# Attention block with shared and top-8 routed expert feed-forward layers

A Trainium2 kernel in raw Bass, and a series of changes to it. Each change is traced through the code, then its result is given.

The kernel walks four batches, each in 256 slots, and each slot handles one tile of the eight-tile ring `TB`. Between the tiles, `timetable(b)` places pieces of other work on the tensor, vector, scalar and sync engines: the rest of the previous batch (normalization, routing, shared feed-forward) and, in batch 0, the front of the later batches. `Pace` hands out the entries whose slot has come, and the pool engine computes reciprocal standard deviations and routing weights beside it. PSUM banks are handed over by the counters `full` and `empty`, SBUF buffers mostly by semaphores that their producers raise, and the routing buffers of the first three batches all lie at one place in `scr`. The rest of the last batch runs in tail programs, with the routed experts and then a loop over 16 output groups with a ring of 14 buffer pairs `yt`.

## The inputs

The reference program's inputs, by name, type and shape:

~~~text
L0_attn_hidden_states: float32 [4, 2048, 256]
L0_attn_Wq: float32 [256, 256]
L0_attn_bq: float32 [256]
L0_attn_Wk: float32 [256, 256]
L0_attn_bk: float32 [256]
L0_attn_Wv: float32 [256, 256]
L0_attn_bv: float32 [256]
L0_attn_Wproj: float32 [16, 256]
L0_attn_log_bandwidth: float32 [16]
L0_ffn_gate_w: float32 [256, 64]
L0_ffn_shared_gate_w: float32 [256, 1]
L0_ffn_shared_gate_up_w: float32 [256, 1024]
L0_ffn_shared_down_w: float32 [512, 256]
L0_ffn_expert_gate_up_w: float32 [64, 256, 256]
L0_ffn_expert_down_w: float32 [64, 128, 256]
~~~

## The kernel

This version passes the check below. Parts that the changes do not touch are left out, as marked.

~~~python
import itertools
import concourse.bass as bass
from concourse import mybir
from contextlib import ExitStack
fp32 = mybir.dt.float32
u32 = mybir.dt.uint32
i32 = mybir.dt.int32
ALU = mybir.AluOpType
ACT = mybir.ActivationFunctionType
AX = mybir.AxisListType
NB, NT, C, H, D = 4, 2048, 256, 16, 16
KB = NT // 128
NE, CAP, TOPK = 64, 128, 8
NI, NS = 128, 512
TOK = NB * NT
NTILE = TOK // 128
NZB = 6
NTB = 8
VW = KB * C + 16
SLOTS = 256
WEIGHTS = {"fst": 10, "fn": 7, "xT": 7, "v": 7, "z": 8, "zT": 3, "cst": 10, "cn": 7, "xst": 10, "hn": 7, "hT": 7, "lg": 4,
           "rm": 15, "re": 8, "sc": 14, "sm": 9, "gu": 7, "dn": 8}
def own_tiles():
    own, ahead = set(), 0
    for b in range(NB):
        _, dv, ac, _ = timetable(b)
        beside = [0] * (SLOTS + 1)
        for e in dv:
            beside[min(e[0], SLOTS)] += WEIGHTS[e[1]]
        for e in ac:
            beside[min(e[0], SLOTS)] -= 5
        for n in range(SLOTS):
            q, i = 4 * b + n // 64, n % 64
            ahead += 7 - beside[n] - (11 if q and 1 <= i < 7 else 0)
            if ahead > 15 and 4 <= i < 60:
                own.add(256 * b + n)
                ahead -= 43
            ahead = max(ahead, -60)
    return own
def view(a, offset, dims):
    return bass.AP(a.tensor, a.offset + offset, [list(a.ap[0])] + [list(d) for d in dims])
def rows_at(blk):
    return 8 + 12 * blk
def rest_at(blk):
    return 60 + 48 * blk
def front_at(f, blk):
    return 2 + 86 * (f - 1) + 10 * blk
def z_at(f, tt):
    return front_at(f, 3) + 20 + 2 * tt
def timetable(b):
    pe, dv, ac, sy = [], [], [], []
    if b:
        p = b - 1
        for k in range(4):
            r = rows_at(k)
            sy += [(r - 4, "a", p, k), (r + 13, "x1", p, k)]
            dv += [(r, "cst", p, k, 0), (r + 1, "cst", p, k, 1), (r + 5, "cn", p, k, 0), (r + 6, "cn", p, k, 1)]
            r = rest_at(k)
            sy += [(r - 2, "xl", p, k), (r + 9, "h", p, k), (r + 31, "cum", p, k), (r + 35, "w2", p, k), (r + 50, "y", p, k)]
            dv += [(r, "xst", p, k, 0), (r + 1, "xst", p, k, 1), (r + 5, "hn", p, k, 0), (r + 6, "hn", p, k, 1),
                   (r + 12, "hT", p, k), (r + 20, "lg", p, k), (r + 21, "rm", p, k), (r + 23, "re", p, k),
                   (r + 28, "sc", p, k), (r + 31, "sm", p, k)]
            ac += [(r + 15, "hT", p, k), (r + 28, "ex", p, k)]
            pe += [(r + 8, "hT", p, k, 0), (r + 9, "hT", p, k, 1), (r + 15, "lg", p, k, 0), (r + 16, "lg", p, k, 1),
                   (r + 24, "mT", p, k)]
            for m in range(4):
                for up in range(2):
                    pe += [(r + 17 + 6 * m + 3 * up, "gu", p, k, m, up)]
                ac += [(r + 23 + 6 * m, "gu", p, k, m)]
                dv += [(r + 24 + 6 * m, "gu", p, k, m)]
            for i in range(2):
                pe += [(r + 42 + 3 * i, "dn", p, k, i)]
                dv += [(r + 46 + 3 * i, "dn", p, k, i)]
    for f in range(1, NB if b == 0 else 0):
        for k in range(4):
            r = front_at(f, k)
            sy += [(r - 3, "x", f, k)]
            dv += [(r - 1, "fst", f, k, 0), (r, "fst", f, k, 1), (r + 3, "fn", f, k, 0), (r + 4, "fn", f, k, 1), (r + 9, "xT", f, k, 0), (r + 9, "xT", f, k, 1)]
            pe += [(r + 5, "xT", f, k, 0), (r + 6, "xT", f, k, 1)]
            for i in range(2):
                pe += [(r + 10 + 2 * i, "v", f, k, i)]
                dv += [(r + 14 + 2 * i, "v", f, k, i)]
                sy += [(r + 15 + 2 * i, "vs", f, k, i)]
        for tt in range(16):
            pe += [(z_at(f, tt), "z", f, tt)]
            sy += [(z_at(f, tt) - 5, "ml", f, tt)]
        r = z_at(f, 15)
        dv += [(r + 6, "z", f), (r + 13, "zT", f)]
        pe += [(r + 7, "zT", f)]
        sy += [(r + 14, "zq", f)]
    if b + 1 < NB:
        sy += [(204 + 4 * kb, "vl", b + 1, kb) for kb in range(KB)]
    for n in range(NZB, NB * H):
        if (n - NZB) // H == b:
            s = 64 * ((n - NZB) % H // 4) + 61 + (n - NZB) % 4
            sy += [(s, "zb", n)]
    if b == 0:
        sy += [(12 + 12 * i, "zero", i) for i in range(NTILE // 4 + 4)]
    key = lambda e: e[0]
    return sorted(pe, key=key), sorted(dv, key=key), sorted(ac, key=key), sorted(sy, key=key)
def bank_uses():
    use, fills = {}, [0] * 8
    def take(unit, k):
        use[unit] = (k, fills[k])
        fills[k] += 1
# ... lines 106 to 133 left out
def fused_units():
    return [("M", p, hh, cc, tq) for tq in range(4) for p in range(2) for hh in range(2) for cc in range(2)]
def front0_order():
    m = fused_units()
    x = [[("xT", 0, k, 0), ("xT", 0, k, 1)] for k in range(4)]
    o = m[0:12] + x[0] + m[12:16] + x[1] + m[16:22] + x[2] + m[22:28] + x[3] + m[28:32]
    return o + [("bias",), ("z", 0), ("v", 0, 0, 0), ("v", 0, 0, 1), ("zT", 0)] + [("v", 0, k, i) for k in range(1, 4) for i in range(2)]
def gate_units(b, k):
    return [("gu", b, k, m, up) for m in range(4) for up in range(2)]
def tail_first():
    b = NB - 1
    o = [("hT", b, 0, 0), ("hT", b, 0, 1), ("hT", b, 1, 0), ("hT", b, 1, 1), ("lg", b, 0)]
    o += [("hT", b, 2, 0), ("hT", b, 2, 1), ("lg", b, 1), ("hT", b, 3, 0), ("hT", b, 3, 1), ("lg", b, 2), ("lg", b, 3)]
    g = gate_units(b, 0)
    o += g[0:4] + [("mT", b, 0)] + g[4:6] + [("mT", b, 1)] + g[6:8] + [("mT", b, 2)]
    return o + [("mT", b, 3), ("dn", b, 0, 0), ("dn", b, 0, 1)]
def tail_shared():
    b = NB - 1
    o = []
    for k in range(1, 4):
        o += gate_units(b, k) + [("dn", b, k, 0), ("dn", b, k, 1)]
    return o
def shared_in_step(n):
    o = tail_shared()
    return o[n // 2:n // 2 + 1] if n >= 0 and n % 2 == 0 else []
def slots_in_step(n):
    if n % 8 == 3 and n // 8 + 2 < 8:
        return n // 8 + 2
    return None
def tail_order():
    o = tail_first() + [("fs", 0, 0), ("fs", 0, 1), ("fs", 1, 0), ("fs", 1, 1)]
    for n in range(-1, NE + 1):
        g = slots_in_step(n)
        if g is not None:
            o += [("fs", g, 0), ("fs", g, 1)]
        o += shared_in_step(n)
    return o
class Pace:
    def __init__(self, entries):
        self.entries, self.at = entries, 0
    def due(self, slot):
        o = []
        while self.at < len(self.entries) and self.entries[self.at][0] <= slot:
            o.append(self.entries[self.at][1:])
            self.at += 1
        return o
class Count:
    def __init__(self):
        self.n = 0
    def up(self, k=1):
        self.n += k
        return self.n
def build(nc, x, Wq, bq, Wk, bk, WvT, bv, WpT, lbw, gates_w, sgu_w, sdn_w, egu_w, edn_w, out):
    with ExitStack() as ctx:
        pe, act, dve, pool, sp = nc.tensor, nc.scalar, nc.vector, nc.gpsimd, nc.sync
        def sb(name, shape, dt=fp32):
            return ctx.enter_context(nc.sbuf_tensor(name, shape, dt))
        def dram(name, shape):
            return nc.dram_tensor(name, shape, fp32, kind="Internal").ap()
        def sem(name):
            return ctx.enter_context(nc.semaphore(name))
        ZQ = dram("zq_rows", (NB, H, H, 128))
        VD = dram("v_rows", (TOK, C))
        MD = dram("fused_w", (16, 128, 1024))
        XH = dram("h_rows", (TOK + 128, C + NE))
        X1 = dram("x1_rows", (TOK, C))
        Y = [dram(f"y_rows{i}", (TOK + 128, C)) for i in range(2)]
        CUM = dram("cum_rows", (NE, NTILE, 128))
        TB = sb("TB", [128, NTB * NT])
        ZB = sb("ZB", [128, NZB * NT])
        V = sb("V", [128, VW])
        ctxn = sb("ctxn", [128, KB, C])
        scr = sb("scr", [128, 4608])
        XF = sb("XF", [128, 2, NT])
# ... lines 208 to 212 left out
        bqc = sb("bqc", [128, 2])
        bkc = sb("bkc", [128, 2])
        ident = sb("ident", [128, 128])
        bw = sb("bw", [128, 4, H + 1])
        bb = bw[:, 0, :]
        bt = bw[:, 1:4, :]
        kz = sb("kz", [128, 2, C])
        ib = sb("ib", [128, H + 1])
        nib = sb("nib", [128, H])
        qb = sb("qb", [128, 2])
        nzk = [sb(f"nzk{i}", [128, C]) for i in range(NB)]
        mhalf = sb("mhalf", [128, 4])
        st6 = [sb(f"st6{i}", [128, 4, 6]) for i in range(5)]
        mv = [sb(f"mv{i}", [128, 4, 2]) for i in range(5)]
        ve = [sb(f"ve{i}", [128, 4]) for i in range(5)]
        rs = [sb(f"rs{i}", [128, 4]) for i in range(5)]
        zero = sb("zero", [128, 256])
        sg = sb("sg", [128, KB])
        carry = sb("carry", [NE, 1])
        scol = sb("scol", [128, 1])
        scoli = sb("scoli", [128, 1], i32)
        ps = [ctx.enter_context(nc.psum_tensor(f"ps{i}", [128, 512], fp32)) for i in range(8)]
        full = [sem(f"full{k}") for k in range(8)]
        empty = [sem(f"empty{k}") for k in range(8)]
        use, _ = bank_uses()
# ... lines 238 to 246 left out
        q_w, q_wv, q_ffw, q_zero = sem("q_w"), sem("q_wv"), sem("q_ffw"), sem("q_zero")
        s_bd, s_const, s_zero, s_pad, s_sp, s_b = (sem(n) for n in ("s_bd", "s_const", "s_zero", "s_pad", "s_sp", "s_b"))
        s_v, s_p, s_a = sem("s_v"), sem("s_p"), sem("s_a")
        s_fmv, s_frs, s_fn = sem("s_fmv"), sem("s_frs"), sem("s_fn")
        s_cmv, s_crs, s_cn = sem("s_cmv"), sem("s_crs"), sem("s_cn")
        s_xmv, s_xrs, s_h = sem("s_xmv"), sem("s_xrs"), sem("s_h")
        s_omv, s_ors = sem("s_omv"), sem("s_ors")
        s_xs = sem("s_xs")
        q_x = [sem(f"q_x{i}") for i in range(4)]
        q_a = [sem(f"q_a{i}") for i in range(4)]
        q_x1 = [sem(f"q_x1{i}") for i in range(4)]
        q_h = [sem(f"q_h{i}") for i in range(4)]
        q_zq, q_y, q_zy = sem("q_zq"), sem("q_y"), sem("q_zy")
        s_e, s_ex, s_w0, s_sm, s_wn = sem("s_e"), sem("s_ex"), sem("s_w0"), sem("s_sm"), sem("s_wn")
        q_cum = [sem(f"q_cum{i}") for i in range(4)]
        q_w2 = [sem(f"q_w2{i}") for i in range(4)]
        xT_v = x.rearrange("b (k i p) c -> b k p i c", p=128, i=4)
        VDv = VD.rearrange("(n i p) c -> n p i c", p=128, i=4)
        X1v = X1.rearrange("(n i p) c -> n p i c", p=128, i=4)
        XHv = XH[0:TOK, :].rearrange("(n i p) c -> n p i c", p=128, i=4)
        Yv = [y_[0:TOK, :].rearrange("(n i p) c -> n p i c", p=128, i=4) for y_ in Y]
        outv = out.rearrange("b (k i p) c -> (b k) p i c", p=128, i=4)
        T0, S0 = TB[:, 0:1], scr[:, 0:1]
        X0 = XF[:, 0, 0:1]
        vst = view(S0, 3072, [[C, 2], [1, C]])
        zqs = view(S0, 3584, [[1, 256]])
# ... lines 273 to 276 left out
        BD = view(Z0, 0, [[128, 16], [1, 128]])
        BDsum = view(Z0, 2048, [[1, 128]])
        wqk = [view(Z0, 4096 + 512 * p, [[C, 2], [1, C]]) for p in range(2)]
        def fused_of(tt):
            return view(T0, 1024 * tt, [[512, 2], [1, 512]])
        def fused_piece(unit):
            _, p, hh, cc, tq = unit
            return view(T0, 4096 * tq + 512 * cc + 256 * p + 128 * hh, [[1024, 4], [1, 128]])
        def mbuf(t):
            return view(S0, 1024 * (t % 3), [[512, 2], [1, 512]])
        def x_in(b, k):
            if b == 0:
                return view(ctxn[:, 0, 0:1], 1024 * k, [[512, 2], [256, 2], [1, 256]])
            return view(X0, 512 * k, [[NT, 2], [256, 2], [1, 256]])
        def xT_of(b, k):
            return XF[:, :, 512 * k:512 * k + 512]
        def logits(b, k):
            return view(S0, 260 * k if b == last else 3392, [[NE + 1, 4], [1, NE + 1]])
        def rows4(a):
            return [a[:, i, :] for i in range(4)]
        def x_rows(b, k):
            return [x_in(b, k)[:, i // 2, i % 2, :] for i in range(4)]
        last = NB - 1
        def x_of(b, k):
            return view(T0, 1024 * k, [[256, 4], [1, 256]]) if b == last else view(S0, 1024 * (k % 2), [[256, 4], [1, 256]])
        def x1_of(b, k):
            return x_of(b, k) if b == last else view(S0, 0, [[256, 4], [1, 256]])
        def h_of(b, k):
            return view(T0, 4096 + 1024 * k, [[256, 4], [1, 256]]) if b == last else view(S0, 1024, [[256, 4], [1, 256]])
        def hT_of(b, k):
            return XF[:, :, 512 * k:512 * k + 512] if b == last else view(X0, 1024 * (k % 2), [[512, 2], [1, 512]])
        def before_hT(b, k):
            if b == last:
                return "dn", b - 1, 3, 1
            if k > 1:
                return "gu", b, k - 2, 3, 1
            return ("gu", b - 1, k + 2, 3, 1) if b else ("z", last)
        def act_of(b):
            return view(T0, 4096, [[512, 4], [1, 512]]) if b == last else view(X0, 2048, [[512, 4], [1, 512]])
        def y_of(b, k):
            return view(T0, 1024 * k, [[256, 4], [1, 256]]) if b == last else view(S0, 1024, [[256, 4], [1, 256]])
        def routing(b, k):
            base, o = (T0, 8192 + 1344 * k) if b == last else (S0, 2048)
            b64 = (TB if b == last else scr)[0:NE, 0:1]
            return (view(base, o, [[64, 4], [1, 64]]), view(base, o + 256, [[64, 4], [1, 64]]),
                    view(base, o + 512, [[65, 4], [1, 65]]), view(base, o + 772, [[8, 4], [1, 8]]),
                    view(base, o + 804, [[1, 4]]), view(base, o + 808, [[1, 4]]), view(b64, o + 812, [[1, 512]]))
        def distances(n):
            if n in own:
                return s_dist, sum(i in own for i in range(n + 1))
            return s_abs, sum(i not in own for i in range(n + 1))
        def row_used(o):
            tiles = [256 * (o // H) + 64 * (o % H // 4) + 4 * kb + o % 4 for kb in range(KB)]
            ends = [[n for n in tiles if (n in own) == e][-1:] for e in (False, True)]
            return [distances(n[0]) for n in ends if n]
        def piece_done(t):
            f, tt = t // 16 + 1, t % 16
            if tt == 15:
                k, m = use["z", f]
                return full[k], m + 1
            return s_zm, 15 * (f - 1) + tt + 1
        def tile_used(n):
            if n % 64 == 63:
                k, m = use["q", n // 64, 3]
                return full[k], m + 1
            return s_used, n + 1 - n // 64
        def tile(e):
            return TB[:, (e % NTB) * NT:(e % NTB + 1) * NT]
        def zrow(n):
            return ZB[:, (n % NZB) * NT:(n % NZB + 1) * NT]
        CS = view(ctxn[:, 0, 0:1], 0, [[128, 32], [1, 128]])
# ... lines 348 to 357 left out
        GC = view(E0, 3008, [[128, 4], [1, 128]])
        t2_ = view(E0, 3520, [[128, 4], [1, 128]])
        order = [32 * (g % 2) + 8 * (g // 2) + i for g in range(8) for i in range(8)]
        NX = 6
        AHEAD = NX - 2
        wplace = [view(S0, 1040 + 768 * i, [[1, 768]]) for i in range(4)] + [view(T0, 14720 + 768 * i, [[1, 768]]) for i in range(2)]
        wplace += [view(T0, 6144 + 768 * i, [[1, 768]]) for i in range(2)] + [view(T0, 8192 + 768 * i, [[1, 768]]) for i in range(6)]
        NW = len(wplace)
# ... lines 366 to 372 left out
        WX = 8192
# ... lines 374 to 382 left out
        x1s += [rows4(view(wsdn[:, 0, 0:1], 0, [[256, 4], [1, 256]]))]
        x1s += [rows4(view(E0, 1024 * i, [[256, 4], [1, 256]])) for i in range(4)]
        def chain_of(n):
            return n % 2
        def added_before(n):
            return sum(chain_of(i) == chain_of(n) for i in range(n))
        NF = 5
        NG = NTILE // 4
        NX1 = 9
        NY = 14
        AHEAD_Y = 9
        q_f = [sem(f"q_f{i}") for i in range(NG)]
        q_o, q_o2 = sem("q_o"), sem("q_o2")
        s_fs, s_nm, s_fa, s_fo = sem("s_fs"), sem("s_nm"), sem("s_fa"), sem("s_fo")
        yt = [[view(a_, o + 1024 * c, [[256, 4], [1, 256]]) for c in range(2)]
              for a_, o in [(T0, 2048 * i) for i in range(2, 8)] + [(a_, 2048 * i) for a_ in (S0, V[:, 0:1], ctxn[:, 0, 0:1], X0)
                                                                 for i in range(2)]]
        nm = [view(bw[:, 0, 0:1], 4 * i, [[1, 4]]) for i in range(NG)]
        def fetched(n):
            return 48 if n >= NX1 else 32
        def sync_program():
            for k in range(4):
                for i in range(2):
                    sp.dma_start(x_in(0, k)[:, i], xT_v[0, k][:, 2 * i:2 * i + 2, :]).then_inc(q_x[k], 16)
            sp.wait_ge(s_bd, 1)
# ... lines 408 to 432 left out
        def sync_stage(what, b, k=0, i=0):
# ... lines 434 to 497 left out
            elif what == "cum":
                kk, m = use["mT", b, k]
                sp.wait_ge(empty[kk], m + 1)
                sp.dma_start(CUM[:, 16 * b + 4 * k:16 * b + 4 * k + 4, :].rearrange("e i t -> e (i t)"),
                             routing(b, k)[6]).then_inc(q_cum[k], 16)
            elif what == "w2":
                sp.wait_ge(s_wn, 4 * b + k + 1)
                sp.dma_start(XHv[4 * b + k][:, :, C:C + NE], routing(b, k)[0]).then_inc(q_w2[k], 16)
            elif what == "y":
                kk, m = use["dn", b, k, 1]
                sp.wait_ge(empty[kk], m + 1)
                sp.dma_start(Yv[0][4 * b + k], y_of(b, k)).then_inc(q_y, 16)
        def sync_expert(n):
            s = n % NW
            if n >= NW:
                k, m = use["ed", n - NW]
                sp.wait_ge(full[k], m + 1)
            sp.dma_start(wgu[s], egu_w[order[n]].rearrange("(k p) f -> p k f", p=128)).then_inc(q_ew[s], 16)
            sp.dma_start(wdn[s], edn_w[order[n]]).then_inc(q_ew[s], 16)
        def sync_x1(n, done):
            if n == 8:
                for i in range(4):
                    sp.dma_start(x1s[n][i], X1v[n][:, i, :]).then_inc(done, 16)
            else:
                r = x1s[n][0]
                sp.dma_start(view(r, 0, [[256, 4], [1, 256]]), X1v[n]).then_inc(done, 16)
        def sync_cum(h, i, j):
            sp.dma_start(CS[64 * h + i:64 * h + j],
                         CUM[32 * h:32 * h + 32, i:j].rearrange("e i t -> i e t")).then_inc(q_cs, 16)
        def sync_tail():
            b = last
            for k in range(4):
                sync_stage("a", b, k)
# ... lines 531 to 547 left out
            for k in range(4):
                sp.wait_ge(q_x1[k], 64)
                sp.wait_ge(q_h[k], 64)
                for c in range(2):
                    kk, mm = use["hT", b, k, c]
                    sp.wait_ge(full[kk], mm + 1)
            for n in range(6, 8):
                sync_expert(n)
            for k in range(5):
                if k < 4:
                    sync_stage("cum", b, k)
                if k:
                    sp.wait_ge(q_cum[k - 1], 64)
                    for h in range(2):
                        sync_cum(h, 44 + 4 * k, 48 + 4 * k)
            for k in range(4):
                sync_stage("w2", b, k)
            for k in range(4):
                sp.wait_ge(q_w2[k], 64)
            for n in range(8, NW):
                sync_expert(n)
            for n in range(2, NE - NW + 2):
                sync_expert(n + NW - 2)
            for c in range(2):
                sp.wait_ge(q_sc[c], 16 * sum(chain_of(i) == c for i in range(NE)))
            k, m = use["dn", b, 3, 1]
            sp.wait_ge(full[k], m + 1)
            for n in range(AHEAD_Y):
                sync_load(n)
            for n in range(NG):
                sp.wait_ge(s_fo, n + 1)
                sp.dma_start(outv[n], yt[n % NY][0]).then_inc(q_o2 if n < NG - NY else q_o, 16)
                if n + AHEAD_Y < NG:
                    sync_load(n + AHEAD_Y)
            sp.wait_ge(q_o2, 16 * (NG - NY))
            sp.wait_ge(q_o, 16 * NY)
            sp.wait_ge(q_zero, 48)
        def sync_load(n):
            if n == NY:
                sp.wait_ge(q_o2, 16 * (NG - NY))
            for c in range(2):
                sp.dma_start(yt[n % NY][c], Yv[c][n]).then_inc(q_f[n], 16)
            if n >= NX1:
                sync_x1(n, q_f[n])
        def flip(unit, src4, c):
            k, m = use[unit]
            for i in range(4):
                ins = pe.transpose(ps[k][:, 128 * i:128 * i + 128], src4[i][:, 128 * c:128 * c + 128], ident[:, :])
            ins.then_inc(full[k], 1)
        def tensor_stage(what, b, k=0, i=0, up=0):
            unit = {"gu": (what, b, k, i, up), "zT": (what, b), "lg": (what, b, k), "mT": (what, b, k),
                    "z": (what, b)}.get(what, (what, b, k, i))
            bank, m = use[unit]
            if m and (what != "z" or k == 0) and (what != "lg" or i == 0):
                pe.wait_ge(empty[bank], m)
            if what == "xT":
                pe.wait_ge(s_fn, 4 * b + k + 1)
                if b == 0 and k == 0:
                    pe.wait_ge(s_const, 2)
                flip(unit, x_rows(b, k), i)
            elif what == "v":
# ... lines 609 to 638 left out
            elif what == "zT":
# ... lines 640 to 643 left out
                ins.then_inc(full[bank], 1)
            elif what == "hT":
                pe.wait_ge(s_h, 4 * b + k + 1)
                flip(unit, rows4(h_of(b, k)), i)
            elif what == "lg":
                for c in range(2):
                    kk, mm = use["hT", b, k, c]
                    pe.wait_ge(empty[kk], mm + 1)
                pe.wait_ge(q_ffw, 48)
# ... lines 653 to 658 left out
            elif what == "mT":
                pe.wait_ge(s_e, 4 * b + k + 1)
                M4 = routing(b, k)[1]
                for t in range(4):
                    ins = pe.transpose(ps[bank][0:NE, 128 * t:128 * t + 128], M4[:, t, :], ident[:, :])
# ... lines 664 to 681 left out
        def tensor_quad_out(q, t):
            kk, mm = use["q", q, t]
            k, m = use["qt", q, t]
            pe.wait_ge(empty[kk], mm + 1)
            if m:
                pe.wait_ge(empty[k], m)
            for i in range(4):
                ins = pe.transpose(ps[k][:, 128 * i:128 * i + 128], cT[t % 2][:, 128 * i:128 * i + 128], ident[:, :])
            ins.then_inc(full[k], 1)
        def tensor_fused(unit):
            k, m = use[unit]
            _, p, hh, cc, tq = unit
            if m:
                pe.wait_ge(empty[k], m)
            pe.wait_ge(q_w, 224)
            pe.matmul(ps[k][:, :], wqk[p][:, hh, 128 * cc:128 * cc + 128], BD[:, 4 * tq:4 * tq + 4, :],
                      start=True, stop=True).then_inc(full[k], 1)
        def tensor_bias():
            k, m = use["bias",]
            pe.wait_ge(empty[k], m)
            pe.wait_ge(s_bds, 1)
            for hh in range(2):
                pe.matmul(ps[k][:, hh:hh + 1], BDsum, bqc[:, hh:hh + 1], start=True, stop=True)
                ins = pe.matmul(ps[k][:, 128 + 128 * hh:256 + 128 * hh], view(bkc[:, hh:hh + 1], 0, [[0, 128]]), BDsum,
                                start=True, stop=True)
            ins.then_inc(full[k], 1)
# ... lines 708 to 821 left out
        def scalar_stage(what, b, k=0, m=0):
# ... lines 823 to 830 left out
            elif what == "ex":
                act.wait_ge(s_e, 4 * b + k + 1)
                E4 = routing(b, k)[2]
                act.activation(E4, E4, ACT.Exp).then_inc(s_ex, 1)
            elif what == "gu":
                bank, u = use["gu", b, k, m, 0]
# ... lines 837 to 931 left out
        def vector_stats(s, src4, done, v, half=None):
            rows = (0, 1, 2, 3) if half is None else (2 * half, 2 * half + 1)
            for i in rows:
                ins = dve.bn_stats(st6[s][:, i, :], src4[i])
            ins.then_inc(s_v, 1)
            dve.wait_ge(s_v, v.up())
            for i in rows:
                ins = dve.bn_aggr(mv[s][:, i, :], st6[s][:, i, :])
            if half != 0:
                ins.then_inc(done, 1)
        def vector_norm(s, dst4, src4, done, half):
            for i in (2 * half, 2 * half + 1):
                ins = dve.tensor_scalar(dst4[i], src4[i], mv[s][:, i, 0:1], rs[s][:, i:i + 1],
                                        ALU.subtract, ALU.mult)
            if half:
                ins.then_inc(done, 1)
        def vector_both(v, what, b, k):
            vector_stage(v, what, b, k, 0)
            vector_stage(v, what, b, k, 1)
        def vector_stage(v, what, b, k=0, i=0):
# ... lines 952 to 997 left out
            elif what == "cn":
                dve.wait_ge(s_crs, 4 * b + k + 1)
                c4 = ctxn[:, 4 * k:4 * k + 4, :]
                vector_norm(k, rows4(c4), rows4(c4), s_cn, i)
                if b == last and i:
                    dve.wait_ge(s_cn, 4 * b + k + 1)
                    dve.wait_ge(q_a[k], 16 * (b + 1))
                    dve.tensor_tensor(x_of(b, k), x_of(b, k), c4, ALU.subtract).then_inc(s_xs, 1)
            elif what == "xst":
                if b == last:
                    dve.wait_ge(s_xs, 4 * b + k + 1)
                else:
                    dve.wait_ge(q_xl, 16 * (4 * b + k + 1))
                vector_stats(k, rows4(x1_of(b, k)), s_xmv, v, i)
            elif what == "hn":
                dve.wait_ge(s_xrs, 4 * b + k + 1)
                if b != last:
                    if k:
                        dve.wait_ge(q_y, 16 * (4 * b + k))
                    else:
                        dve.wait_ge(q_x1[3], 16 * (b + 1))
                vector_norm(k, rows4(h_of(b, k)), rows4(x1_of(b, k)), s_h, i)
            elif what == "hT":
                bank, u = use["hT", b, k, 0]
                dve.wait_ge(full[bank], u + 1)
                kk, mm = use[before_hT(b, k)]
                dve.wait_ge(full[kk], mm + 1)
                dve.tensor_copy(hT_of(b, k)[:, 0, :], ps[bank][:, :]).then_inc(empty[bank], 1)
            elif what == "lg":
                bank, u = use["lg", b, k]
                dve.wait_ge(full[bank], u + 1)
                if b == k == 0:
                    dve.wait_ge(q_zq, 32 * NB)
                    for j in range(2):
                        dve.wait_ge(q_vs[j], 16 * 4 * last)
                dve.tensor_copy(logits(b, k),
                                view(ps[bank][:, 0:1], 0, [[65, 4], [1, 65]])).then_inc(empty[bank], 1)
            elif what == "rm":
                R4, M4, E4, mx, sm, sg4, cm = routing(b, k)
                kk, mm = use["lg", b, k]
                dve.wait_ge(empty[kk], mm + 1)
                if b != last and (b or k):
                    dve.wait_ge(q_w2[(k - 1) % 4], 16 * (b + (k > 0)))
                    dve.wait_ge(q_cum[(k - 1) % 4], 16 * (b + (k > 0)))
                for t in range(4):
                    ins = dve.max(mx[:, t, :], logits(b, k)[:, t, 0:NE])
                ins.then_inc(s_v, 1)
                dve.wait_ge(s_v, v.up())
                for t in range(4):
                    ins = dve.match_replace(out=R4[:, t, :], in_to_replace=mx[:, t, :], in_values=logits(b, k)[:, t, 0:NE],
                                            imm_value=-3.0e38)
                ins.then_inc(s_v, 1)
                v.up()
            elif what == "re":
                R4, M4, E4, mx, sm, sg4, cm = routing(b, k)
                L4 = logits(b, k)[:, :, 0:NE]
                dve.tensor_tensor(E4[:, :, 0:64], L4, view(mx, 0, [[8, 4], [0, 64]]), ALU.subtract)
                dve.tensor_scalar(E4[:, :, 64:65], logits(b, k)[:, :, 64:65], -1.0, None, ALU.mult)
                dve.wait_ge(s_v, v.n)
                dve.tensor_tensor(M4, R4, L4, ALU.not_equal).then_inc(s_e, 1)
            elif what == "sc":
                bank, u = use["mT", b, k]
                cm = routing(b, k)[6]
                dve.wait_ge(full[bank], u + 1)
                dve.wait_ge(s_v, v.n)
                dve.tensor_tensor_scan(cm, ps[bank][0:NE, :], view(zero[0:NE, 0:1], 0, [[0, 512]]), carry[:, :],
                                       ALU.add, ALU.add).then_inc(empty[bank], 1)
                dve.wait_ge(empty[bank], u + 1)
                dve.tensor_copy(carry[:, :], cm[:, 511:512]).then_inc(s_v, 1)
                v.up()
            elif what == "sm":
                R4, M4, E4, mx, sm, sg4, cm = routing(b, k)
                dve.wait_ge(s_w0, 4 * b + k + 1)
                dve.wait_ge(s_ex, 4 * b + k + 1)
                dve.tensor_reduce(sm, R4, AX.X, ALU.add).then_inc(s_v, 1)
                dve.wait_ge(s_v, v.up())
                dve.reciprocal(sm, sm).then_inc(s_sm, 1)
                dve.tensor_scalar(sg4, E4[:, :, 64], 1.0, None, ALU.add).then_inc(s_v, 1)
                dve.wait_ge(s_v, v.up())
                dve.reciprocal(sg[:, 4 * k:4 * k + 4], sg4).then_inc(s_v, 1)
                v.up()
            elif what == "gu":
                bank, u = use["gu", b, k, i, 1]
                dve.wait_ge(full[bank], u + 1)
                kk, mm = use["gu", b, k, i, 0]
                dve.wait_ge(empty[kk], mm + 1)
                a = act_of(b)
                dve.tensor_tensor(a[:, i, :], a[:, i, :], ps[bank][:, :], ALU.mult).then_inc(empty[bank], 1)
            elif what == "dn":
                bank, u = use["dn", b, k, i]
                dve.wait_ge(full[bank], u + 1)
                dve.wait_ge(s_v, v.n)
                if b != last:
                    dve.wait_ge(q_h[k], 16 * (b + 1))
                else:
                    dve.wait_ge(q_x1[k], 64)
                    dve.wait_ge(s_h, 16)
                for t in range(2):
                    ti = 2 * i + t
                    ins = dve.tensor_scalar(y_of(b, k)[:, ti, :], ps[bank][:, 256 * t:256 * t + 256],
                                            sg[:, 4 * k + ti:4 * k + ti + 1], None, ALU.mult)
                ins.then_inc(empty[bank], 1)
        def vector_quad_copy(q, t):
            bank, u = use["q", q, t]
            dve.wait_ge(full[bank], u + 1)
            if q or t > 1:
                k, m = use["qt", q if t > 1 else q - 1, (t - 2) % 4]
                dve.wait_ge(full[k], m + 1)
            dve.tensor_copy(cT[t % 2][:, :], ps[bank][:, :]).then_inc(empty[bank], 1)
        def vector_quad_scale(q, t):
            bank, u = use["qt", q, t]
            b = q // 4
            dve.wait_ge(full[bank], u + 1)
            if b:
                dve.wait_ge(s_xs, 4 * b)
            dve.tensor_copy(view(ctxn[:, 0, 0:1], 4 * t * C + 64 * (q % 4), [[C, 4], [16, 4], [1, 16]]),
                            view(ps[bank][:, 0:1], 0, [[128, 4], [32, 4], [1, 16]])).then_inc(empty[bank], 1)
        def vector_quad_out(q, step):
            if step < 4:
                vector_quad_copy(q, step)
            if step >= 2:
                vector_quad_scale(q, step - 2)
        def vector_program():
# ... lines 1121 to 1143 left out
            for unit in front0_order():
                if unit[0] == "xT" and unit[3]:
                    vector_stage(v, "xT", 0, unit[2], 0)
                    for e in itertools.islice(rows, 2 if unit[2] == 0 else 1):
                        vector_both(v, *e)
# ... lines 1149 to 1167 left out
            for b in range(NB):
                pace = Pace(timetable(b)[1])
                vector_columns(b)
                for n in range(SLOTS):
# ... lines 1172 to 1178 left out
                    T = tile(256 * b + n)
# ... lines 1180 to 1191 left out
        def vector_columns(b):
            dve.wait_ge(s_nz, b + 1)
            if b:
                dve.wait_ge(s_bump, 256 * b)
            dve.tensor_scalar(kz[:, 0, :], nzk[b][:, :], -2.0, None, ALU.mult)
            dve.tensor_scalar(kz[:, 1, :], nzk[b][:, :], -1.0, 1.0, ALU.mult, ALU.add).then_inc(s_kz, 1)
# ... lines 1198 to 1240 left out
        def vector_tail(v):
            b = last
            for k in range(4):
                vector_both(v, "cst", b, k)
# ... lines 1245 to 1247 left out
            for k in range(4):
                vector_both(v, "hn", b, k)
                vector_stage(v, "hT", b, k)
                if k:
                    vector_stage(v, "lg", b, k - 1)
            vector_stage(v, "lg", b, 3)
            for k in range(4):
                vector_stage(v, "rm", b, k)
                vector_stage(v, "re", b, k)
                if k:
                    vector_stage(v, "gu", b, 0, k - 1)
                if k > 1:
                    vector_stage(v, "sc", b, k - 2)
            vector_stage(v, "gu", b, 0, 3)
            vector_stage(v, "sc", b, 2)
            vector_stage(v, "sc", b, 3)
            for k in range(4):
                vector_stage(v, "sm", b, k)
            vector_stage(v, "dn", b, 0, 0)
            vector_stage(v, "dn", b, 0, 1)
            dve.wait_ge(*tile_used(1023))
            for h in range(2):
                dve.tensor_scalar(pick[64 * h:64 * h + 64, 0:1], scol[64 * h:64 * h + 64, :], 128.0,
                                  -8064.0 - 8192.0 * h, ALU.mult, ALU.add)
            dve.memset(pick[:, 1:2], 1.0)
            dve.tensor_scalar(nsc, scol[:, 0:1], -1.0, None, ALU.mult)
            dve.tensor_scalar(sc8, scol[:, 0:1], 8064.0, None, ALU.add).then_inc(s_pick, 1)
            k, m = use["pv",]
            dve.wait_ge(full[k], m + 1)
            dve.tensor_copy(prev_c, ps[7][:, 0:32]).then_inc(empty[7], 1)
            dve.wait_ge(empty[7], m + 1)
# ... lines 1279 to 1283 left out
            for n in range(-1, NE + 1):
# ... lines 1285 to 1289 left out
                if n >= 0:
                    for unit in shared_in_step(n - 1):
                        if unit[0] == "dn":
                            vector_stage(v, "dn", b, unit[2], unit[3])
                        elif unit[4]:
                            vector_stage(v, "gu", b, unit[2], unit[3])
                if n + 1 < NE:
                    e = n + 1
# ... lines 1298 to 1307 left out
            vector_sum(0, v)
            for n in range(NG):
                if n + 1 < NG:
                    vector_sum(n + 1, v)
                s = n % NF
# ... lines 1313 to 1315 left out
                for i in range(4):
                    ins = dve.scalar_tensor_tensor(yt[n % NY][0][:, i, :], yt[n % NY][0][:, i, :], rs[s][:, i:i + 1], x1s[n][i],
                                                   ALU.mult, ALU.add)
                ins.then_inc(s_fo, 1)
        def vector_sum(n, v):
            s = n % NF
            dve.wait_ge(q_f[n], fetched(n))
            t = yt[n % NY][0]
            dve.tensor_tensor(t, t, yt[n % NY][1], ALU.add).then_inc(s_fs, 1)
            dve.wait_ge(s_fs, n + 1 + max(0, n - 12))
            if n >= 12:
                dve.tensor_tensor(t, t, y_of(last, n - 12), ALU.add).then_inc(s_fs, 1)
                dve.wait_ge(s_fs, 2 * n - 10)
            vector_stats(s, rows4(yt[n % NY][0]), s_omv, v)
        def pool_rstd(s, moments, n, done, p, eps=1e-5):
            pool.wait_ge(moments, n)
            pool.tensor_scalar(ve[s][:, :], view(mv[s][:, 0, 1:2], 0, [[2, 4]]), eps, None, ALU.add).then_inc(s_p, 1)
            pool.wait_ge(s_p, p.up())
            pool.tensor_tensor(rs[s][:, :], ve[s][:, :], mhalf[:, 0:4], ALU.pow).then_inc(done, 1)
        def pool_route(b, k):
            R4, M4, E4, mx, sm, sg4, cm = routing(b, k)
            pool.wait_ge(s_ex, 4 * b + k + 1)
            pool.tensor_tensor(R4, E4[:, :, 0:64], M4, ALU.mult).then_inc(s_w0, 1)
            pool.wait_ge(s_sm, 4 * b + k + 1)
            pool.tensor_tensor(R4, R4, view(sm, 0, [[1, 4], [0, 64]]), ALU.mult).then_inc(s_wn, 1)
        def pool_program():
            p = Count()
            pool.memset(BD, 0.0).then_inc(s_bd, 1)
            pool.memset(ident[:, :], 0.0).then_inc(s_p, 1)
            pool.wait_ge(s_p, p.up())
            pool.affine_select(out=ident[:, :], in_=ident[:, :], compare_op=ALU.not_equal, fill=1.0, base=0,
                               pattern=[[-1, 128]], channel_multiplier=1).then_inc(s_const, 1)
            pool.memset(mhalf[:, :], -0.5).then_inc(s_const, 1)
            pool.iota(scoli[:, :], pattern=[[0, 1]], base=0, channel_multiplier=1).then_inc(s_p, 1)
            pool.wait_ge(s_p, p.up())
            pool.tensor_copy(scol[:, :], scoli[:, :]).then_inc(s_const, 1)
            pool.wait_ge(s_const, 3)
            for k in range(4):
                pool_rstd(k, s_fmv, k + 1, s_frs, p)
            for b in range(NB):
                if b:
                    for k in range(4):
                        pool_rstd(k, s_cmv, 4 * (b - 1) + k + 1, s_crs, p, 1e-5 * NT * NT)
                        pool.wait_ge(s_cn, 4 * (b - 1) + k + 1)
                        pool.wait_ge(q_a[k], 16 * b)
                        pool.tensor_tensor(x_of(b - 1, k), x_of(b - 1, k), ctxn[:, 4 * k:4 * k + 4, :],
                                           ALU.subtract).then_inc(s_xs, 1)
                    for k in range(4):
                        pool_rstd(k, s_xmv, 4 * (b - 1) + k + 1, s_xrs, p)
                        pool_route(b - 1, k)
                else:
                    for n in range(4, 4 * NB):
                        pool_rstd(n % 4, s_fmv, n + 1, s_frs, p)
            b = last
            for k in range(4):
                pool_rstd(k, s_cmv, 4 * b + k + 1, s_crs, p, 1e-5 * NT * NT)
            for k in range(4):
                pool_rstd(k, s_xmv, 4 * b + k + 1, s_xrs, p)
            pool.wait_ge(*tile_used(1023))
            pool.iota(ioi, pattern=[[1, 128]], base=0, channel_multiplier=0).then_inc(s_p, 1)
            pool.wait_ge(s_p, p.up())
            pool.tensor_copy(iof, ioi).then_inc(s_iota, 1)
            pool.memset(shift, 0.0).then_inc(s_p, 1)
            pool.wait_ge(s_p, p.up())
            pool.affine_select(out=shift, in_=shift, compare_op=ALU.not_equal, fill=1.0, base=1,
                               pattern=[[-1, 128]], channel_multiplier=1).then_inc(s_p, 1)
            pool.wait_ge(s_p, p.up())
            pool.memset(shift[:, 64:65], 0.0).then_inc(s_shift, 1)
            for k in range(4):
                pool_route(b, k)
            for k in range(4):
                pool.wait_ge(q_h[k], 64)
                pool.wait_ge(q_w2[k], 64)
                pool.wait_ge(q_cum[k], 64)
            pool.wait_ge(q_zero, 48)
            for n in range(AHEAD):
                pool_gather(n)
            for n in range(-1, NE + 1):
                if 0 <= n and n + AHEAD < NE:
                    pool_gather(n + AHEAD)
                if n > 1:
                    pool_add(n - 2)
            pool_add(NE - 1)
            for n in range(NG):
                s = n % NF
                pool_rstd(s, s_omv, n + 1, s_ors, p)
# ... lines 1402 to 1406 left out
        def pool_gather(n):
            s = n % NX
            pool.wait_ge(s_idx, 2 * (n // 8) + 2)
            if n >= NX:
                k, m = use["ed", n - NX]
                pool.wait_ge(empty[k], m + 1)
            pool.indirect_dma_start(xe[s], None, XH, bass.IndirectOffsetOnAxis(
                ap=idx2[:, order[n]:order[n] + 1].bitcast(u32), axis=0)).then_inc(q_xe[s], 16)
# ... lines 1415 to 1433 left out
_A = 'L0_attn_'
_F = 'L0_ffn_'
def kernel(**inputs):
# ... lines 1437 to 1454 left out
    for n, a in lay.items():
        a = _np.ascontiguousarray(a)
        arrays["in_" + n] = a
        args.append(nc.dram_tensor("in_" + n, a.shape, _mybir.dt.from_np(a.dtype), kind="ExternalInput").ap())
    out = nc.dram_tensor("out_0", (4, 2048, 256), _mybir.dt.float32, kind="ExternalOutput").ap()
# ... lines 1460 to 1463 left out
~~~

## The check

Each version is built for the chip and then run in the instruction-level simulator with its race detector on. The run must end, and the outputs must be finite and agree with the reference within bounds. A version can fail by a data race (a PSUM bank conflict among them), a semaphore race, a deadlock, NaN or inf, wrong values, a read of memory that it has not written, or a refusal by the build. The simulator fills memory that was never written with NaN and refuses most reads of bytes that still belong to an earlier tile.

## Change 1, to the kernel above

~~~diff
--- before.py
+++ after.py
@@ -19,7 +19,7 @@
 VW = KB * C + 16
 SLOTS = 256
 WEIGHTS = {"fst": 10, "fn": 7, "xT": 7, "v": 7, "z": 8, "zT": 3, "cst": 10, "cn": 7, "xst": 10, "hn": 7, "hT": 7, "lg": 4,
-           "rm": 15, "re": 8, "sc": 14, "sm": 9, "gu": 7, "dn": 8}
+           "rm": 15, "re": 8, "sc": 14, "sm": 5, "sg": 4, "gu": 7, "dn": 8}
 def own_tiles():
     own, ahead = set(), 0
     for b in range(NB):
~~~

The change lowers the "sm" entry of `WEIGHTS` from 9 to 5 and adds an "sg" entry of 4, which `own_tiles` may use when it picks tiles. Two things are to be checked: whether every count from `distances` and `row_used` on `s_dist` and `s_abs` matches the set that `own_tiles` now returns, and whether every name that `timetable` puts in `dv` has a key in `WEIGHTS`.

`distances(n)` looks the tile up in `own`. A member gets `s_dist` with `sum(i in own for i in range(n + 1))`, any other tile gets `s_abs` with `sum(i not in own for i in range(n + 1))`. `row_used` takes the last member and the last non-member among the 16 tiles of a row, drops an empty list by `if n`, and passes each tile through `distances`.

The smaller weight adds 4 to the step of `ahead` at each of the twelve "sm" entries of `timetable(1)` to `timetable(3)`, so members can move, still inside `4 <= i < 60`. Each count is a sum over membership taken at build time, and it moves with the set.

The list `dv` names eighteen kinds of work: "cst", "cn", "xst", "hn", "hT", "lg", "rm", "re", "sc", "sm", "gu", "dn", "fst", "fn", "xT", "v", "z" and "zT". All eighteen keys stay in `WEIGHTS`, "sm" with the value 5. The key "sg" is a nineteenth that `timetable` puts in no `dv` entry, so `WEIGHTS[e[1]]` finds a key for every entry.

Verdict: it passes the check.

Result: the version passed the check.

## Change 2, on top of change 1

~~~diff
--- before.py
+++ after.py
@@ -222,6 +222,7 @@
         qb = sb("qb", [128, 2])
         nzk = [sb(f"nzk{i}", [128, C]) for i in range(NB)]
         mhalf = sb("mhalf", [128, 4])
+        ebase = sb("ebase", [128, 1])
         st6 = [sb(f"st6{i}", [128, 4, 6]) for i in range(5)]
         mv = [sb(f"mv{i}", [128, 4, 2]) for i in range(5)]
         ve = [sb(f"ve{i}", [128, 4]) for i in range(5)]
@@ -257,7 +258,7 @@
         q_x1 = [sem(f"q_x1{i}") for i in range(4)]
         q_h = [sem(f"q_h{i}") for i in range(4)]
         q_zq, q_y, q_zy = sem("q_zq"), sem("q_y"), sem("q_zy")
-        s_e, s_ex, s_w0, s_sm, s_wn = sem("s_e"), sem("s_ex"), sem("s_w0"), sem("s_sm"), sem("s_wn")
+        s_e, s_eg, s_ex, s_w0, s_sm, s_wn = sem("s_e"), sem("s_eg"), sem("s_ex"), sem("s_w0"), sem("s_sm"), sem("s_wn")
         q_cum = [sem(f"q_cum{i}") for i in range(4)]
         q_w2 = [sem(f"q_w2{i}") for i in range(4)]
         xT_v = x.rearrange("b (k i p) c -> b k p i c", p=128, i=4)
@@ -1072,6 +1073,12 @@
                 dve.tensor_reduce(sm, R4, AX.X, ALU.add).then_inc(s_v, 1)
                 dve.wait_ge(s_v, v.up())
                 dve.reciprocal(sm, sm).then_inc(s_sm, 1)
+            elif what == "sg":
+                R4, M4, E4, mx, sm, sg4, cm = routing(b, k)
+                if b == last:
+                    dve.wait_ge(s_ex, 4 * b + k + 1)
+                else:
+                    dve.wait_ge(s_eg, 4 * b + k + 1)
                 dve.tensor_scalar(sg4, E4[:, :, 64], 1.0, None, ALU.add).then_inc(s_v, 1)
                 dve.wait_ge(s_v, v.up())
                 dve.reciprocal(sg[:, 4 * k:4 * k + 4], sg4).then_inc(s_v, 1)
@@ -1263,6 +1270,7 @@
             vector_stage(v, "sc", b, 3)
             for k in range(4):
                 vector_stage(v, "sm", b, k)
+                vector_stage(v, "sg", b, k)
             vector_stage(v, "dn", b, 0, 0)
             vector_stage(v, "dn", b, 0, 1)
             dve.wait_ge(*tile_used(1023))
@@ -1334,8 +1342,16 @@
             pool.tensor_tensor(rs[s][:, :], ve[s][:, :], mhalf[:, 0:4], ALU.pow).then_inc(done, 1)
         def pool_route(b, k):
             R4, M4, E4, mx, sm, sg4, cm = routing(b, k)
+            if b != last:
+                pool.wait_ge(s_e, 4 * b + k + 1)
+                pool.tensor_tensor(E4[:, :, 64:65], view(ebase[:, 0:1], 0, [[0, 4], [0, 1]]), E4[:, :, 64:65],
+                                   ALU.pow).then_inc(s_eg, 1)
+                pool.tensor_tensor(E4[:, :, 0:64], view(ebase[:, 0:1], 0, [[0, 4], [0, 64]]), E4[:, :, 0:64],
+                                   ALU.pow).then_inc(s_ex, 1)
             pool.wait_ge(s_ex, 4 * b + k + 1)
             pool.tensor_tensor(R4, E4[:, :, 0:64], M4, ALU.mult).then_inc(s_w0, 1)
+        def pool_weights(b, k):
+            R4, M4, E4, mx, sm, sg4, cm = routing(b, k)
             pool.wait_ge(s_sm, 4 * b + k + 1)
             pool.tensor_tensor(R4, R4, view(sm, 0, [[1, 4], [0, 64]]), ALU.mult).then_inc(s_wn, 1)
         def pool_program():
@@ -1346,10 +1362,11 @@
             pool.affine_select(out=ident[:, :], in_=ident[:, :], compare_op=ALU.not_equal, fill=1.0, base=0,
                                pattern=[[-1, 128]], channel_multiplier=1).then_inc(s_const, 1)
             pool.memset(mhalf[:, :], -0.5).then_inc(s_const, 1)
+            pool.memset(ebase[:, :], 2.718281828459045).then_inc(s_const, 1)
             pool.iota(scoli[:, :], pattern=[[0, 1]], base=0, channel_multiplier=1).then_inc(s_p, 1)
             pool.wait_ge(s_p, p.up())
             pool.tensor_copy(scol[:, :], scoli[:, :]).then_inc(s_const, 1)
-            pool.wait_ge(s_const, 3)
+            pool.wait_ge(s_const, 4)
             for k in range(4):
                 pool_rstd(k, s_fmv, k + 1, s_frs, p)
             for b in range(NB):
@@ -1362,7 +1379,10 @@
                                            ALU.subtract).then_inc(s_xs, 1)
                     for k in range(4):
                         pool_rstd(k, s_xmv, 4 * (b - 1) + k + 1, s_xrs, p)
+                        if k:
+                            pool_weights(b - 1, k - 1)
                         pool_route(b - 1, k)
+                    pool_weights(b - 1, 3)
                 else:
                     for n in range(4, 4 * NB):
                         pool_rstd(n % 4, s_fmv, n + 1, s_frs, p)
@@ -1383,6 +1403,7 @@
             pool.memset(shift[:, 64:65], 0.0).then_inc(s_shift, 1)
             for k in range(4):
                 pool_route(b, k)
+                pool_weights(b, k)
             for k in range(4):
                 pool.wait_ge(q_h[k], 64)
                 pool.wait_ge(q_w2[k], 64)
~~~

The change adds exponentials by `ALU.pow` to `pool_route` for batches before the last, moves the `sg` reciprocal into its own "sg" stage, and splits `pool_weights` from `pool_route`. Two things are to be checked: whether each block's `E4` is exponentiated exactly once, with one increment of `s_ex`, and whether `sg` is written for every block before its "dn" stage reads it.

For batches before the last, `pool_route` waits for `s_e` at `4 * b + k + 1` and then rewrites `E4` in place by two `ALU.pow` instructions, the second ending in `.then_inc(s_ex, 1)`. `timetable` still lists `(r + 28, "ex", p, k)` in `ac` for the same blocks. That branch waits for the same `s_e` count before `act.activation(E4, E4, ACT.Exp).then_inc(s_ex, 1)`.

In the first block, "re" raises `s_e` to 1 and releases both engines. The pool writes `E4[:, :, 0:64]` in `scr` while the scalar engine reads all 65 columns of the same rows, and neither waits for the other. Block 0 is exponentiated twice in no fixed order, and `s_ex` receives two increments where the waits count one. This is a data race, on a chip as well.

The second place holds another fault. `dv` has no "sg" entry, "sm" no longer reaches the reciprocal into `sg`, and `vector_tail` calls "sg" only for the last batch. The first "dn" would read `sg` unwritten, but it stands at `r + 46`, behind the race at `r + 28`.

Verdict: it fails with a data race.

Result: the version failed with a data race.

~~~text
RaceCondition: Single-core race (core 0)
READ(scr) without proper synchronization with prior op WRITE(scr) which is Pool instruction #60, but this READ is only synchronized with Pool instructions through #58.
Prior Instruction I-18714 :  PL TensorTensor out=[dt.float32@scr_set+2560:[[4608, 128], [65, 4], [1, 64]]] in=[dt.float32@ebase_set:[[1, 128], [0, 4], [0, 64]], dt.float32@scr_set+2560:[[4608, 128], [65, 4], [1, 64]]] op=AluOpType.pow  update:S[s_ex]++1
Current Instruction I-11002 : ACT Activation wait:S[s_e]>=1 out=[dt.float32@scr_set+2560:[[4608, 128], [1, 260]]] in=[dt.float32@scr_set+2560:[[4608, 128], [1, 260]], 0, 1, 0] func=ActivationFunctionType.Exp  update:S[s_ex]++1
~~~

## Change 3, to the kernel above

~~~diff
--- before.py
+++ after.py
@@ -392,7 +392,7 @@
         NY = 14
         AHEAD_Y = 9
         q_f = [sem(f"q_f{i}") for i in range(NG)]
-        q_o, q_o2 = sem("q_o"), sem("q_o2")
+        q_o = sem("q_o")
         s_fs, s_nm, s_fa, s_fo = sem("s_fs"), sem("s_nm"), sem("s_fa"), sem("s_fo")
         yt = [[view(a_, o + 1024 * c, [[256, 4], [1, 256]]) for c in range(2)]
               for a_, o in [(T0, 2048 * i) for i in range(2, 8)] + [(a_, 2048 * i) for a_ in (S0, V[:, 0:1], ctxn[:, 0, 0:1], X0)
@@ -576,15 +576,14 @@
                 sync_load(n)
             for n in range(NG):
                 sp.wait_ge(s_fo, n + 1)
-                sp.dma_start(outv[n], yt[n % NY][0]).then_inc(q_o2 if n < NG - NY else q_o, 16)
+                sp.dma_start(outv[n], yt[n % NY][0]).then_inc(q_o, 16)
                 if n + AHEAD_Y < NG:
                     sync_load(n + AHEAD_Y)
-            sp.wait_ge(q_o2, 16 * (NG - NY))
-            sp.wait_ge(q_o, 16 * NY)
+            sp.wait_ge(q_o, 16 * NG)
             sp.wait_ge(q_zero, 48)
         def sync_load(n):
             if n == NY:
-                sp.wait_ge(q_o2, 16 * (NG - NY))
+                sp.wait_ge(q_o, 32)
             for c in range(2):
                 sp.dma_start(yt[n % NY][c], Yv[c][n]).then_inc(q_f[n], 16)
             if n >= NX1:
~~~

The change removes `q_o2`, counts all output stores on `q_o`, and makes `sync_load` wait for `q_o` at 32 before slots of `yt` are reused. Two things are to be checked: whether the final wait for `16 * NG` on `q_o` covers every store to `outv`, and whether `q_o` at 32 establishes that the stores reading `yt[0][0]` and `yt[1][0]` have finished.

`NG` is 64 // 4 = 16, and the loop issues one store to `outv` per group, each with `.then_inc(q_o, 16)`. The final wait asks for 256, the whole sum of the sixteen stores, so it passes only after each store has posted all of its increments. That place holds.

`sync_load(14)` is called at n = 5, because 5 + `AHEAD_Y` is 14. By then the stores of groups 0 to 5 have been issued, worth 96 on `q_o`, and the wait asks for any 32 of them. The Trainium skill, "DMA: Bandwidth & Descriptors", states that the 16 increments of one DMA come from up to 16 engines that finish independently, and that DMAs in flight on one semaphore fill each other's counts. Eight engines that have each finished four stores give 32 while a ninth still reads `yt[0][0]` for store 0.

The load then writes `yt[14 % 14]`, and `sync_load(15)` writes `yt[1]` without a wait of its own. The count of 32 names no particular stores: a semaphore race.

Verdict: it fails with a semaphore race.

Result: the version failed with a semaphore race.

~~~text
SemaphoreRace: SP (I-1306) waits for semaphore $246 q_o >= 32, which can be met by SP (I-1279) (incremented it to 16), SP (I-1284) (incremented it to 32) and also by SP (I-1299) (incremented it to 80), SP (I-1304) (incremented it to 96): on hardware the wait may pass after either.
~~~

## Change 4, on top of change 1

~~~diff
--- before.py
+++ after.py
@@ -56,11 +56,11 @@
             sy += [(r - 4, "a", p, k), (r + 13, "x1", p, k)]
             dv += [(r, "cst", p, k, 0), (r + 1, "cst", p, k, 1), (r + 5, "cn", p, k, 0), (r + 6, "cn", p, k, 1)]
             r = rest_at(k)
-            sy += [(r - 2, "xl", p, k), (r + 9, "h", p, k), (r + 31, "cum", p, k), (r + 35, "w2", p, k), (r + 50, "y", p, k)]
+            sy += [(r - 2, "xl", p, k), (r + 9, "h", p, k), (r + 31, "cum", p, k), (r + 58, "w2", p, k), (r + 50, "y", p, k)]
             dv += [(r, "xst", p, k, 0), (r + 1, "xst", p, k, 1), (r + 5, "hn", p, k, 0), (r + 6, "hn", p, k, 1),
                    (r + 12, "hT", p, k), (r + 20, "lg", p, k), (r + 21, "rm", p, k), (r + 23, "re", p, k),
-                   (r + 28, "sc", p, k), (r + 31, "sm", p, k)]
-            ac += [(r + 15, "hT", p, k), (r + 28, "ex", p, k)]
+                   (r + 28, "sc", p, k), (r + 40, "sg", p, k), (r + 54, "sm", p, k)]
+            ac += [(r + 15, "hT", p, k)]
             pe += [(r + 8, "hT", p, k, 0), (r + 9, "hT", p, k, 1), (r + 15, "lg", p, k, 0), (r + 16, "lg", p, k, 1),
                    (r + 24, "mT", p, k)]
             for m in range(4):
@@ -222,6 +222,7 @@
         qb = sb("qb", [128, 2])
         nzk = [sb(f"nzk{i}", [128, C]) for i in range(NB)]
         mhalf = sb("mhalf", [128, 4])
+        ebase = sb("ebase", [128, 1])
         st6 = [sb(f"st6{i}", [128, 4, 6]) for i in range(5)]
         mv = [sb(f"mv{i}", [128, 4, 2]) for i in range(5)]
         ve = [sb(f"ve{i}", [128, 4]) for i in range(5)]
@@ -257,7 +258,7 @@
         q_x1 = [sem(f"q_x1{i}") for i in range(4)]
         q_h = [sem(f"q_h{i}") for i in range(4)]
         q_zq, q_y, q_zy = sem("q_zq"), sem("q_y"), sem("q_zy")
-        s_e, s_ex, s_w0, s_sm, s_wn = sem("s_e"), sem("s_ex"), sem("s_w0"), sem("s_sm"), sem("s_wn")
+        s_e, s_eg, s_ex, s_w0, s_sm, s_wn = sem("s_e"), sem("s_eg"), sem("s_ex"), sem("s_w0"), sem("s_sm"), sem("s_wn")
         q_cum = [sem(f"q_cum{i}") for i in range(4)]
         q_w2 = [sem(f"q_w2{i}") for i in range(4)]
         xT_v = x.rearrange("b (k i p) c -> b k p i c", p=128, i=4)
@@ -1072,6 +1073,12 @@
                 dve.tensor_reduce(sm, R4, AX.X, ALU.add).then_inc(s_v, 1)
                 dve.wait_ge(s_v, v.up())
                 dve.reciprocal(sm, sm).then_inc(s_sm, 1)
+            elif what == "sg":
+                R4, M4, E4, mx, sm, sg4, cm = routing(b, k)
+                if b == last:
+                    dve.wait_ge(s_ex, 4 * b + k + 1)
+                else:
+                    dve.wait_ge(s_eg, 4 * b + k + 1)
                 dve.tensor_scalar(sg4, E4[:, :, 64], 1.0, None, ALU.add).then_inc(s_v, 1)
                 dve.wait_ge(s_v, v.up())
                 dve.reciprocal(sg[:, 4 * k:4 * k + 4], sg4).then_inc(s_v, 1)
@@ -1263,6 +1270,7 @@
             vector_stage(v, "sc", b, 3)
             for k in range(4):
                 vector_stage(v, "sm", b, k)
+                vector_stage(v, "sg", b, k)
             vector_stage(v, "dn", b, 0, 0)
             vector_stage(v, "dn", b, 0, 1)
             dve.wait_ge(*tile_used(1023))
@@ -1334,8 +1342,16 @@
             pool.tensor_tensor(rs[s][:, :], ve[s][:, :], mhalf[:, 0:4], ALU.pow).then_inc(done, 1)
         def pool_route(b, k):
             R4, M4, E4, mx, sm, sg4, cm = routing(b, k)
+            if b != last:
+                pool.wait_ge(s_e, 4 * b + k + 1)
+                pool.tensor_tensor(E4[:, :, 64:65], view(ebase[:, 0:1], 0, [[0, 4], [0, 1]]), E4[:, :, 64:65],
+                                   ALU.pow).then_inc(s_eg, 1)
+                pool.tensor_tensor(E4[:, :, 0:64], view(ebase[:, 0:1], 0, [[0, 4], [0, 64]]), E4[:, :, 0:64],
+                                   ALU.pow).then_inc(s_ex, 1)
             pool.wait_ge(s_ex, 4 * b + k + 1)
             pool.tensor_tensor(R4, E4[:, :, 0:64], M4, ALU.mult).then_inc(s_w0, 1)
+        def pool_weights(b, k):
+            R4, M4, E4, mx, sm, sg4, cm = routing(b, k)
             pool.wait_ge(s_sm, 4 * b + k + 1)
             pool.tensor_tensor(R4, R4, view(sm, 0, [[1, 4], [0, 64]]), ALU.mult).then_inc(s_wn, 1)
         def pool_program():
@@ -1346,10 +1362,11 @@
             pool.affine_select(out=ident[:, :], in_=ident[:, :], compare_op=ALU.not_equal, fill=1.0, base=0,
                                pattern=[[-1, 128]], channel_multiplier=1).then_inc(s_const, 1)
             pool.memset(mhalf[:, :], -0.5).then_inc(s_const, 1)
+            pool.memset(ebase[:, :], 2.718281828459045).then_inc(s_const, 1)
             pool.iota(scoli[:, :], pattern=[[0, 1]], base=0, channel_multiplier=1).then_inc(s_p, 1)
             pool.wait_ge(s_p, p.up())
             pool.tensor_copy(scol[:, :], scoli[:, :]).then_inc(s_const, 1)
-            pool.wait_ge(s_const, 3)
+            pool.wait_ge(s_const, 4)
             for k in range(4):
                 pool_rstd(k, s_fmv, k + 1, s_frs, p)
             for b in range(NB):
@@ -1362,7 +1379,10 @@
                                            ALU.subtract).then_inc(s_xs, 1)
                     for k in range(4):
                         pool_rstd(k, s_xmv, 4 * (b - 1) + k + 1, s_xrs, p)
+                        if k:
+                            pool_weights(b - 1, k - 1)
                         pool_route(b - 1, k)
+                    pool_weights(b - 1, 3)
                 else:
                     for n in range(4, 4 * NB):
                         pool_rstd(n % 4, s_fmv, n + 1, s_frs, p)
@@ -1383,6 +1403,7 @@
             pool.memset(shift[:, 64:65], 0.0).then_inc(s_shift, 1)
             for k in range(4):
                 pool_route(b, k)
+                pool_weights(b, k)
             for k in range(4):
                 pool.wait_ge(q_h[k], 64)
                 pool.wait_ge(q_w2[k], 64)
~~~

The change moves the exponentials of earlier batches from the scalar engine to `pool_route`, splits off an "sg" stage and `pool_weights`, and reschedules "sm" and "w2". Two things are to be checked: whether the later "sm" and "w2" finish with `R4` before the next block overwrites it, without a cycle of waits, and whether `s_eg` and `s_ex` order every read of `E4` after its `ALU.pow`.

With `r = rest_at(k)`, "sm" stands at `r + 54`, "w2" at `r + 58`, and the next block's "rm", which writes the shared `R4`, at `r + 69` behind its waits on `q_w2` and `q_cum`. "w2" waits for `s_wn` from `pool_weights`, which waits for `s_sm` from "sm". All of these come before slot `r + 69`.

The next block's "hn" at `r + 53` waits for `s_xrs` ahead of "sm". `pool_program` runs `pool_rstd` for block k + 1 before `pool_weights` for block k, so no circle closes. Block 3's "sm" falls at 258, and `timetable(0)` already lists "zT" at 267 in `dv`.

"ex" has left `ac`, so in batches 0 to 2 each block gives one `s_eg` and one `s_ex`, both from the pool after `s_e`. `ebase` is among the four increments that `pool.wait_ge(s_const, 4)` covers. "sg" reads column 64 after `s_eg`, at `r + 40`, before "dn" at `r + 46`. The product into `R4` waits for `s_ex`, and "sm" waits for both `s_w0` and `s_ex`. The next "re" overwrites `E4` at `r + 71`, behind the same `q_w2` wait.

Verdict: it passes the check.

Result: the version passed the check.

## Change 5, on top of change 4

~~~diff
--- before.py
+++ after.py
@@ -1366,7 +1366,7 @@
             pool.iota(scoli[:, :], pattern=[[0, 1]], base=0, channel_multiplier=1).then_inc(s_p, 1)
             pool.wait_ge(s_p, p.up())
             pool.tensor_copy(scol[:, :], scoli[:, :]).then_inc(s_const, 1)
-            pool.wait_ge(s_const, 4)
+            pool.wait_ge(s_const, 3)
             for k in range(4):
                 pool_rstd(k, s_fmv, k + 1, s_frs, p)
             for b in range(NB):
~~~

The change lowers the pool engine's wait on `s_const` from 4 to 3, while four pool instructions still increment that semaphore. Two things are to be checked: whether the memset of `ebase` is ordered before the `ALU.pow` instructions in `pool_route` that read it, and whether the `tensor_copy` into `scol` is ordered before every later read of `scol`.

Four pool instructions raise `s_const`, in this order: the `affine_select` on `ident`, the memset of `mhalf`, the memset of `ebase`, and the `tensor_copy` into `scol`. The Trainium skill, "TensorE: Matmul & The Clock Gate", gives the GPSIMD queue as strict FIFO on each Q7 core, so the copy cannot finish on any core ahead of the memset of `ebase`. A count of 3 therefore stands for the first three. `pool.wait_ge(s_const, 3)` precedes the first `pool_rstd` call and the whole batch loop, so `ebase` and `mhalf` are written before `pool_route` or `pool_rstd` reads them.

The printed reads of `scol` are on the vector engine in `vector_tail`, for `pick`, `nsc` and `sc8`. Before them, the four "hn" stages of the last batch wait for `s_xrs` at 13 to 16. Those increments come from the `ALU.pow` in `pool_rstd`, which follows the copy in the pool's queue, so by the same FIFO order the copy has finished on every core. Those reads do not need the pool's wait on `s_const`, so its fourth count can go.

Verdict: it passes the check.

Result: the version passed the check.

## Change 6, on top of change 4

~~~diff
--- before.py
+++ after.py
@@ -1073,12 +1073,6 @@
                 dve.tensor_reduce(sm, R4, AX.X, ALU.add).then_inc(s_v, 1)
                 dve.wait_ge(s_v, v.up())
                 dve.reciprocal(sm, sm).then_inc(s_sm, 1)
-            elif what == "sg":
-                R4, M4, E4, mx, sm, sg4, cm = routing(b, k)
-                if b == last:
-                    dve.wait_ge(s_ex, 4 * b + k + 1)
-                else:
-                    dve.wait_ge(s_eg, 4 * b + k + 1)
                 dve.tensor_scalar(sg4, E4[:, :, 64], 1.0, None, ALU.add).then_inc(s_v, 1)
                 dve.wait_ge(s_v, v.up())
                 dve.reciprocal(sg[:, 4 * k:4 * k + 4], sg4).then_inc(s_v, 1)
@@ -1270,7 +1264,6 @@
             vector_stage(v, "sc", b, 3)
             for k in range(4):
                 vector_stage(v, "sm", b, k)
-                vector_stage(v, "sg", b, k)
             vector_stage(v, "dn", b, 0, 0)
             vector_stage(v, "dn", b, 0, 1)
             dve.wait_ge(*tile_used(1023))
~~~

The change removes the "sg" branch from `vector_stage` and its call in `vector_tail`, so that the "sm" branch again computes `sg4` and `sg`. Two things are to be checked: whether the wait on `s_ex` in "sm" also covers the `ALU.pow` on `E4[:, :, 64:65]`, and whether `timetable` places the write of each block's `sg` before the "dn" stages that read it.

`pool_route` issues the `ALU.pow` on `E4[:, :, 64:65]` first and the one on `E4[:, :, 0:64]`, which raises `s_ex`, second. The Trainium skill, "TensorE: Matmul & The Clock Gate", gives the GPSIMD queue as strict FIFO on each Q7 core, so the second cannot finish on any core before the first. The wait of "sm" for `s_ex` at `4 * b + k + 1` covers column 64, and the first place holds.

`timetable` keeps "sg" at `r + 40`, "dn" at `r + 46` and `r + 49`, and "sm" at `r + 54`. The "sg" entry has lost its branch, so it issues nothing, and `dve.reciprocal(sg[:, 4 * k:4 * k + 4], sg4)` now runs inside "sm".

For block 0 of batch 0, r is 60. The first "dn" comes at slot 106 and scales by `sg[:, 0:1]` and `sg[:, 1:2]`, while "sm" writes `sg[:, 0:4]` only at slot 114. Its `dve.wait_ge(s_v, v.n)` counts work already issued and cannot wait for that write. This is the first block of all, so those columns of `sg` are read before anything has written them.

Verdict: it reads memory that it has not written, or goes out of bounds.

Result: the version read memory that it had not written, or went out of bounds.

~~~text
RuntimeError: Attempt to read data for sbuf tensor sg (id: 53) accessed memory that's uninitialized
~~~
